# A change to a kernel

A Trainium2 kernel in Tile for eight cores. Each change is traced through the code before it is run; then its result is given, and at the end why.

## The inputs

From the reference program:

~~~python
kernel_name = 'mk_flamingo_gated_d1_seqx_r8_21f7b5'
~~~

The reference program's inputs, by name, type and shape, before any split over the cores:

~~~text
x: bfloat16 [64, 64, 256]
ctx_2048: bfloat16 [64, 64, 256]
g_xattn: bfloat16 [1]
g_ffn: bfloat16 [1]
L0_xattn_Wq: bfloat16 [256, 256]
L0_xattn_Wk: bfloat16 [256, 256]
L0_xattn_Wv: bfloat16 [256, 256]
L0_ffn_w_gate: bfloat16 [1024, 256]
L0_ffn_w_up: bfloat16 [1024, 256]
L0_ffn_w_down: bfloat16 [256, 1024]
~~~

## The kernel

This version passes the check below.

~~~python
import math
import ml_dtypes
import numpy as np
from concourse import bass_isa, mybir
from concourse.kernels.custom_comms.operand import get_peer_info
from concourse.libnrt import ArmIdentity
BF = mybir.dt.bfloat16
F32 = mybir.dt.float32
ALU = mybir.AluOpType
ACT = mybir.ActivationFunctionType
CORES = ("core_a", "core_b", "hbm")
N_ARMS = 128
def input_shard_spec():
    return {
        "x": (CORES, None, None),
        "ctx_2048": (CORES, None, None),
        "L0_ffn_w_gate": (CORES, None),
        "L0_ffn_w_up": (CORES, None),
        "L0_ffn_w_down": (None, CORES),
    }
def _constants():
    p = np.arange(128)
    ones8 = ((p[:, None] // 8) == (np.arange(32)[None, :] % 16)) * 0.125
    back = [(np.arange(128)[:, None] == 32 * r + (p[None, :] // 8)) for r in range(4)]
    masks = ((p[:, None] // 8) % 4) == np.arange(4)[None, :]
    return np.concatenate([ones8, masks, *back], axis=1).astype(ml_dtypes.bfloat16)
def kernel(tc, ins, outs):
    nc = tc.nc
    x_in, c_in, out = ins["x"], ins["ctx_2048"], outs[0]
    groups = [list(range(8))]
    pa_of = {ArmIdentity(k, n=N_ARMS).logical: ArmIdentity(k, n=N_ARMS).pa for k in range(N_ARMS)}
    with (
        tc.sbuf_pool(name="const", bufs=1) as cp,
        tc.sbuf_pool(name="work", bufs=1) as wp,
        tc.psum_pool(name="psB", bufs=7) as psB,
        tc.psum_pool(name="psW", bufs=1) as psW,
    ):
        def ps(shape, dt, name):
            return psB.tile(shape, dt, tag="B", name=name)
        wall = wp.tile([128, 8, 768], BF, name="wall")
        recv = wp.tile([128, 8, 4, 256], BF, name="recv")
        with tc.collective(replica_groups=groups, shared_outs=[wall[:], recv[:]], sems=4) as cc:
            x = wp.tile([128, 4, 256], BF, name="x")
            ctx = wp.tile([128, 4, 256], BF, name="ctx")
            wq = wp.tile([128, 2, 256], BF, name="wq")
            wkv = wp.tile([128, 2, 2, 256], BF, name="wkv")
            wgu = wp.tile([128, 2, 256], BF, name="wgu")
            wd = wp.tile([128, 2, 128], BF, name="wd")
            cons = cp.tile([128, 36 + 512], BF, name="cons")
            gg = cp.tile([128, 2], BF, name="gg")
            table = nc.inline_tensor(_constants(), name="own_consts")
            xr = x_in[:, :, :].rearrange("(t b) n d -> (b n) t d", b=2)
            cr = c_in[:, :, :].rearrange("(t b) n d -> (b n) t d", b=2)
            nc.scalar.preload_act_table_set("natural_log_exp_and_others")
            nc.sync.dma_start(x[:, 0:2, :], xr[:, 0:2, :])
            nc.scalar.dma_start(wkv[:, 0], ins["L0_xattn_Wk"][:, :].rearrange("(p two) i -> p two i", two=2))
            nc.sync.dma_start(wkv[:, 1], ins["L0_xattn_Wv"][:, :].rearrange("(p two) i -> p two i", two=2))
            nc.scalar.dma_start(ctx[:, 0:2, :], cr[:, 0:2, :])
            nc.sync.dma_start(wq[:], ins["L0_xattn_Wq"][:, :].rearrange("(o p) i -> p o i", p=128))
            nc.sync.dma_start(ctx[:, 2:4, :], cr[:, 2:4, :])
            nc.sync.dma_start(x[:, 2:4, :], xr[:, 2:4, :])
            nc.sync.dma_start(cons[:, 0:548], table[:, 0:548])
            nc.sync.dma_start(gg[:, 1:2], ins["g_ffn"][None, :].to_broadcast([128, 1]))
            nc.sync.dma_start(wgu[:, 0, :], ins["L0_ffn_w_gate"][:, :])
            nc.sync.dma_start(wgu[:, 1, :], ins["L0_ffn_w_up"][:, :])
            nc.sync.dma_start(wd[:], ins["L0_ffn_w_down"][:, :].rearrange("(o p) i -> p o i", p=128))
            nc.sync.dma_start(gg[:, 0:1], ins["g_xattn"][None, :].to_broadcast([128, 1]))
            zeros = cp.tile([128, 512], BF, name="zeros")
            nc.vector.memset(zeros[:], 0.0)
            ident = cp.tile([128, 128], BF, name="ident")
            nc.gpsimd.memset(ident[:], 1.0)
            nc.gpsimd.affine_select(out=ident[:], in_=ident[:], pattern=[[-1, 128]], compare_op=ALU.is_equal,
                                    fill=0.0, base=0, channel_multiplier=1)
            ident = ident[:]
            ones8 = cons[:, 0:32]
            ones_col = cp.tile([128, 1], BF, name="ones_col")
            nc.gpsimd.memset(ones_col[:], 1.0)
            ones_col = ones_col[:]
            euler = cp.tile([128, 1], F32, name="euler")
            negone = cp.tile([128, 1], F32, name="negone")
            back = [cons[:, 36 + r * 128 : 164 + r * 128] for r in range(4)]
            masks = cp.tile([128, 4], F32, name="masks")
            tg = cp.tile([128, 2], F32, name="tg")
            eps = cp.tile([128, 1], F32, name="eps")
            neghalf = cp.tile([128, 1], F32, name="neghalf")
            nc.gpsimd.memset(neghalf[:], -0.5)
            nc.gpsimd.memset(eps[0:64, :], 1e-6)
            nc.gpsimd.memset(eps[64:128, :], 1e-11)
            epsvar = cp.tile([128, 64], BF, name="epsvar")
            nc.gpsimd.memset(epsvar[:], 1e-6 / 256)
            epsvar = epsvar[:]
            vbt = wp.tile([128, 4, 32, 9], BF, name="vb")
            nc.gpsimd.memset(vbt[:], 1.0)
            nc.gpsimd.tensor_copy(masks[:], cons[:, 32:36])
            nc.gpsimd.memset(euler[:], math.e)
            nc.gpsimd.memset(negone[:], -1.0)
            steps = {}
            def step(f):
                steps[f.__name__.rstrip("_")] = f
                return f
            def move(eng, dst, src):
                (eng.copy if eng is nc.scalar else eng.tensor_copy)(dst, src)
            def scaled(eng, dst, src, col):
                if eng is nc.scalar:
                    eng.activation(dst, src, ACT.Copy, scale=col)
                else:
                    eng.tensor_scalar(dst, src, col, None, ALU.mult)
            def rsqrt(dst, src, e, tmp):
                nc.scalar.activation(tmp, src, ACT.Ln, bias=e)
                nc.scalar.activation(dst, tmp, ACT.Exp, scale=-0.5)
            def halves(h):
                return slice(h * 256, (h + 1) * 256)
            P = {}
            warm = psW.tile([128, 512], F32, name="warm")
            @step
            def fill(n):
                for c0 in range(0, n, 512):
                    c = min(512, n - c0)
                    nc.tensor.matmul(warm[:, 0:c], zeros[:, 0:128], zeros[:, 0:c], start=True, stop=True)
            st = wp.tile([128, 4, 6], F32, name="st")
            mv = wp.tile([128, 4, 2], F32, name="mv")
            xc_t = wp.tile([128, 4, 256], BF, name="xc")
            @step
            def bn(h):
                for t in (h * 2, h * 2 + 1):
                    nc.vector.bn_stats(st[:, t, :], x[:, t, :])
                for t in (h * 2, h * 2 + 1):
                    nc.vector.bn_aggr(mv[:, t, :], st[:, t, :])
            @step
            def xn(h):
                for t in (h * 2, h * 2 + 1):
                    nc.vector.tensor_scalar(xc_t[:, t, :], x[:, t, :], mv[:, t, 0:1], None, ALU.subtract)
            cTt = wp.tile([128, 2, 512], BF, name="cT")
            xTt = wp.tile([128, 2, 512], BF, name="xT")
            wT = {w: wp.tile([128, 2, 256], BF, name=w + "T") for w in ("wq", "wk", "wv")}
            def transposed(key, blocks):
                P[key] = pt = ps([128, 1024], BF, key)
                for i, b in enumerate(blocks):
                    nc.tensor.transpose(pt[:, i * 128 : (i + 1) * 128], b, ident)
            def token_blocks(src, h):
                return [src[:, t, ib * 128 : (ib + 1) * 128] for ib in range(2) for t in (h * 2, h * 2 + 1)]
            def weight_blocks(src):
                return [src(ob)[:, ib * 128 : (ib + 1) * 128] for ib in range(2) for ob in range(2)]
            def untile(key, dst, eng):
                move(eng, dst, P[key][:, 0:512].rearrange("p (a b) -> p a b", a=2))
            @step
            def tc_(h):
                transposed("tc%d" % h, token_blocks(ctx, h))
            @step
            def tx(h):
                transposed("tx%d" % h, token_blocks(xc_t, h))
            @step
            def cT(h, eng):
                untile("tc%d" % h, cTt[:, :, halves(h)], eng)
            @step
            def xT(h, eng):
                untile("tx%d" % h, xTt[:, :, halves(h)], eng)
            xsq = wp.tile([128, 2, 512], BF, name="xsq")
            @step
            def xq(h, eng):
                if eng is nc.scalar:
                    eng.activation(xsq[:, :, halves(h)], xTt[:, :, halves(h)], ACT.Square)
                else:
                    eng.tensor_tensor(xsq[:, :, halves(h)], xTt[:, :, halves(h)], xTt[:, :, halves(h)], ALU.mult)
            steps["twk"] = lambda: transposed("twk", weight_blocks(lambda ob: wkv[:, ob, 0, :]))
            steps["twv"] = lambda: transposed("twv", weight_blocks(lambda ob: wkv[:, ob, 1, :]))
            steps["twq"] = lambda: transposed("twq", weight_blocks(lambda ob: wq[:, ob, :]))
            steps["wkT"] = lambda eng: untile("twk", wT["wk"][:], eng)
            steps["wvT"] = lambda eng: untile("twv", wT["wv"][:], eng)
            steps["wqT"] = lambda eng: untile("twq", wT["wq"][:], eng)
            steps["tge"] = lambda: nc.scalar.activation(tg[:], gg[:], ACT.Exp, scale=2.0)
            def gate():
                nc.vector.tensor_scalar(tg[:], tg[:], 1.0, None, ALU.add)
                nc.vector.reciprocal(tg[:], tg[:])
                nc.vector.tensor_scalar(tg[:], tg[:], -2.0, 1.0, ALU.mult, ALU.add)
            steps["tg"] = gate
            mine = wp.tile([128, 768], BF, name="mine")
            @step
            def tf():
                P["tf"] = pt = ps([128, 1024], BF, "tffn")
                for wi in range(2):
                    for ib in range(2):
                        nc.tensor.transpose(pt[:, (wi * 2 + ib) * 128 : (wi * 2 + ib + 1) * 128],
                                            wgu[:, wi, ib * 128 : (ib + 1) * 128], ident)
                for o in range(2):
                    nc.tensor.transpose(pt[:, (4 + o) * 128 : (5 + o) * 128], wd[:, o, :], ident)
            @step
            def mi(eng):
                move(eng, mine[:, 0:512], P["tf"][:, 0:512])
                scaled(eng, mine[:, 512:768], P["tf"][:, 512:768], tg[:, 1:2])
            def share_weights():
                cc.remote_dma_broadcast_einops(wall[:], mine[:], remote_sem=cc.sems[0], repeat="R p f -> S p R f")
                cc.wait_inc(cc.sems[0], 16, acquire=[wall[:]])
            steps["wall"] = share_weights
            knt = wp.tile([128, 2, 512], BF, name="kn")
            qnt = wp.tile([128, 2, 512], BF, name="qn")
            qm = wp.tile([128, 2, 4, 512], BF, name="qm")
            raw = wp.tile([128, 2, 2, 512], BF, name="raw")
            sq = wp.tile([128, 2, 2, 512], BF, name="sq")
            lnq = wp.tile([128, 2, 256], F32, name="lnq")
            rstd_t = wp.tile([128, 2, 256], BF, name="rstd")
            for c, name in enumerate("kq"):
                def proj(h, c=c):
                    P[c, h] = p = ps([128, 512], F32, "kq")
                    w, rhs = ((wT["wk"], cTt), (wT["wq"], xTt))[c]
                    for ft in range(2):
                        for ib in range(2):
                            nc.tensor.matmul(p[:, ft * 256 : (ft + 1) * 256], w[:, ib, ft * 128 : (ft + 1) * 128],
                                             rhs[:, ib, halves(h)], start=ib == 0, stop=ib == 1)
                def square(h, c=c):
                    nc.scalar.activation(sq[:, h, c, :], P[c, h][:], ACT.Square)
                def keep(h, eng, c=c):
                    move(eng, raw[:, h, c, :], P[c, h][:])
                def headsums(h, c=c):
                    if ("ss", h) not in P:
                        P["ss", h] = ps([128, 256], F32, "ss")
                    ss = P["ss", h]
                    if c == 1:
                        for ib in range(2):
                            nc.tensor.matmul(ss[64:128, :], epsvar, xsq[:, ib, halves(h)], start=ib == 0, stop=False,
                                             skip_group_check=True)
                    for ft in range(2):
                        r0 = c * 64 + ft * 32
                        nc.tensor.matmul(ss[r0 : r0 + 32, :], ones8, sq[:, h, c, ft * 256 : (ft + 1) * 256],
                                         start=c == 0, stop=True, skip_group_check=True)
                def spread(h, c=c):
                    P["rb", c, h] = rb = ps([128, 512], F32, "rb")
                    for ft in range(2):
                        nc.tensor.matmul(rb[:, ft * 256 : (ft + 1) * 256], back[c * 2 + ft], rstd_t[:, h, :],
                                         start=True, stop=True)
                def normed(h, c=c):
                    nc.vector.tensor_tensor(
                        (knt, qnt)[c][:, :, halves(h)], raw[:, h, c, :].rearrange("p (f n) -> p f n", f=2),
                        P["rb", c, h][:].rearrange("p (f n) -> p f n", f=2), ALU.mult)
                for suffix, f in zip("psrhbn", (proj, square, keep, headsums, spread, normed)):
                    steps[name + suffix] = f
            @step
            def rstd(h):
                rsqrt(rstd_t[:, h, :], P["ss", h][:], eps[:], lnq[:, h, :])
            @step
            def m(h, j, eng):
                scaled(eng, qm[:, :, j, halves(h)], qnt[:, :, halves(h)], masks[:, j : j + 1])
            @step
            def pv(h):
                P["pv", h] = p = ps([128, 2, 256], F32, "pv")
                wv = wT["wv"]
                for t in range(2):
                    c0 = h * 256 + t * 128
                    for ib in range(2):
                        nc.tensor.matmul(p[:, t, 0:128], cTt[:, ib, c0 : c0 + 128], wv[:, ib, 0:128],
                                         start=ib == 0, stop=ib == 1)
                    for b in range(2):
                        for ib in range(2):
                            nc.tensor.matmul(p[(1 - b) * 64 : (2 - b) * 64, t, 128:256],
                                             cTt[:, ib, c0 + b * 64 : c0 + b * 64 + 64], wv[:, ib, 128:256],
                                             start=ib == 0, stop=ib == 1)
            @step
            def vb(t, eng):
                scaled(eng, vbt[:, t, :, 0:8], P["pv", t // 2][:, t % 2, :].rearrange("p (h d) -> p h d", d=8), tg[:, 0:1])
            ex = wp.tile([128, 4, 4, 4, 2, 64], BF, name="ex")
            on = wp.tile([128, 4, 256], BF, name="on")
            x2 = wp.tile([128, 4, 256], BF, name="x2")
            rec = wp.tile([128, 4, 32], F32, name="rec")
            @step
            def S(t, g):
                P["s", t, g] = ps([128, 512], F32, "s")
                scores_into(P["s", t, g], t, g)
            def scores_into(sp, t, g):
                for ft in range(2):
                    for b in range(2):
                        tok = slice(t * 128 + b * 64, t * 128 + b * 64 + 64)
                        r = (b + ft) % 2
                        nc.tensor.matmul(
                            sp[r * 64 : (r + 1) * 64, :].rearrange("p (j f n) -> p j f n", j=4, f=2)[:, :, ft, :],
                            knt[g * 32 : (g + 1) * 32, ft, tok], qm[g * 32 : (g + 1) * 32, ft, :, tok],
                            start=True, stop=True, skip_group_check=True)
            @step
            def E(t, g):
                nc.scalar.activation(ex[:, t, g].rearrange("p j f n -> p (j f n)"), P["s", t, g][:], ACT.Exp, scale=8.0**-0.5)
            @step
            def M(t, g):
                if g == 0:
                    P["po", t] = [ps([128, 16, 9], F32, "po") for _ in range(2)]
                attend(t, g)
            def attend(t, g):
                for j in range(4):
                    for ft in range(2):
                        i = g * 4 + j
                        for b in range(2):
                            r = (b + ft) % 2
                            rows = slice(r * 64, (r + 1) * 64)
                            nc.tensor.matmul(P["po", t][ft][b * 64 : (b + 1) * 64, i, :], ex[rows, t, g, j, ft, :],
                                             vbt[rows, t, ft * 16 + i, :], start=True, stop=True)
            @step
            def pr(t):
                for ft in range(2):
                    nc.vector.reciprocal(rec[:, t, ft * 16 : (ft + 1) * 16], P["po", t][ft][:, :, 8])
            @step
            def pn(t):
                for ft in range(2):
                    nc.vector.tensor_tensor(
                        on[:, t, ft * 128 : (ft + 1) * 128].rearrange("p (h d) -> p h d", d=8), P["po", t][ft][:, :, 0:8],
                        rec[:, t, ft * 16 : (ft + 1) * 16].unsqueeze(2).to_broadcast([128, 16, 8]), ALU.mult)
            steps["px"] = lambda t: nc.vector.tensor_tensor(x2[:, t, :], on[:, t, :], x[:, t, :], ALU.add)
            xmt = wp.tile([128, 4, 256], BF, name="xm")
            xn2 = wp.tile([128, 2, 512], BF, name="xn2")
            hid = wp.tile([128, 8, 512], BF, name="hid")
            res = wp.tile([128, 4, 256], BF, name="res")
            st2 = wp.tile([128, 4, 6], F32, name="st2")
            mv2 = wp.tile([128, 4, 2], F32, name="mv2")
            rs2 = wp.tile([128, 4], F32, name="rs2")
            act = wp.tile([128, 4, 2, 512], BF, name="act")
            steps["pb"] = lambda t: nc.vector.bn_stats(st2[:, t, :], x2[:, t, :])
            steps["pa"] = lambda t: nc.vector.bn_aggr(mv2[:, t, :], st2[:, t, :])
            steps["pe"] = lambda t: nc.vector.tensor_scalar(rs2[:, t : t + 1], mv2[:, t, 1:2], 1e-5, None, ALU.add)
            steps["pw"] = lambda t: nc.gpsimd.tensor_tensor(rs2[:, t : t + 1], rs2[:, t : t + 1], neghalf[:], ALU.pow)
            steps["xm"] = lambda t: nc.vector.tensor_scalar(
                xmt[:, t, :], x2[:, t, :], mv2[:, t, 0:1], rs2[:, t : t + 1], ALU.subtract, ALU.mult)
            @step
            def tm(t):
                P["tm", t] = ps([128, 2, 128], BF, "tm")
                flip(t)
            def flip(t):
                for ib in range(2):
                    nc.tensor.transpose(P["tm", t][:, ib, :], xmt[:, t, ib * 128 : (ib + 1) * 128], ident)
            steps["xt"] = lambda t: nc.vector.tensor_copy(xn2[:, :, t * 128 : (t + 1) * 128], P["tm", t][:])
            steps["tab"] = lambda: nc.scalar.preload_act_table_set("silu_and_others")
            def hidden(t, r, c):
                for k in range(4):
                    for ib in range(2):
                        c0 = c * 256 + ib * 128
                        nc.tensor.matmul(P["gu", c, t, r][:, k * 128 : (k + 1) * 128], wall[:, r * 4 + k, c0 : c0 + 128],
                                         xn2[:, ib, t * 128 : (t + 1) * 128], start=ib == 0, stop=ib == 1)
            for c, name in enumerate("GU"):
                def new_hidden(t, r, c=c):
                    P["gu", c, t, r] = ps([128, 512], F32, "gu")
                    hidden(t, r, c)
                steps[name] = new_hidden
            steps["L"] = lambda t, r: nc.scalar.activation(act[:, t, r, :], P["gu", 0, t, r][:], ACT.Silu)
            steps["H"] = lambda t, r: nc.vector.tensor_tensor(
                hid[:, r * 4 : r * 4 + 4, t * 128 : (t + 1) * 128], P["gu", 1, t, r][:].rearrange("p (k n) -> p k n", k=4),
                act[:, t, r, :].rearrange("p (k n) -> p k n", k=4), ALU.mult)
            @step
            def O(t):
                P["o", t] = p = ps([128, 256], F32, "pd")
                for o in range(8):
                    nc.tensor.matmul(p[:], hid[:, o, t * 128 : (t + 1) * 128], wall[:, o, 512:768], start=o == 0, stop=o == 7)
            steps["R"] = lambda t: nc.vector.tensor_tensor(res[:, t, :], P["o", t][:], x2[:, t, :], ALU.add)
            steps["send"] = lambda *tiles: send(1 + max(0, tiles[-1] - 1), list(tiles))
            squares, over = act[:, 0:2], act[:, 2, 0, :]
            count = wp.tile([128, 1], BF, name="count")
            flag = wp.tile([1, 1], mybir.dt.int32, name="flag")
            @step
            def fa(h, c):
                v = (knt, qnt)[c][:, :, halves(h)]
                nc.gpsimd.tensor_tensor(squares[:, h, c, :].rearrange("p (f n) -> p f n", f=2), v, v, ALU.mult)
            @step
            def fb():
                P["ms"] = p = ps([128, 512], F32, "ms")
                for h in range(2):
                    for c in range(2):
                        for ft in range(2):
                            r0 = c * 64 + ft * 32
                            nc.tensor.matmul(p[r0 : r0 + 32, halves(h)], ones8, squares[:, h, c, ft * 256 : (ft + 1) * 256],
                                             start=True, stop=True, skip_group_check=True)
            @step
            def fc():
                with nc.allow_low_precision("only whether the count is zero matters"):
                    nc.vector.tensor_scalar(over, P["ms"][:], 2.0, 0.0, ALU.is_gt, ALU.add, accum_out=count[:])
            @step
            def fp():
                P["count"] = p = ps([128, 8], F32, "count")
                nc.tensor.matmul(p[0:1, 0:1], count[:], ones_col, start=True, stop=True)
            @step
            def fd():
                nc.vector.tensor_copy(flag[:], P["count"][0:1, 0:1])
            @step
            def fl():
                P["bad"] = nc.values_load(
                    flag[0:1, 0:1], skip_runtime_bounds_check_because="it is only compared with 0",
                    engines=(mybir.EngineType.Pool,))
            g1 = wp.tile([128, 8192], F32, name="g1")
            g2 = wp.tile([128, 9216], F32, name="g2")
            g3 = wp.tile([128, 72, 2, 64], BF, name="g3")
            gk = wp.tile([128, 128], F32, name="gk")
            gv = wp.tile([128, 16, 9], F32, name="gv")
            gr = wp.tile([128, 8], F32, name="gr")
            gs = g1[:, 0:1024].rearrange("p (h n) -> p h n", n=64)
            gm = g2[:, 0:2048].rearrange("p (b h n) -> p b h n", b=2, n=64)
            gx = g2[:, 2048:4096].rearrange("p (b h n) -> p b h n", b=2, n=64)
            g1h = g1[:].bitcast(BF).rearrange("p (f n) -> p f n", n=128)
            g2h = g2[:].bitcast(BF)[:, 0:16384].rearrange("p (f n) -> p f n", n=128)
            bands = [slice(0, 64), slice(64, 128)]
            def fold(ap, w):
                while w > 1:
                    w //= 2
                    nc.gpsimd.tensor_tensor(ap[:, :, 0:w], ap[:, :, 0:w], ap[:, :, w : 2 * w], ALU.add)
            def on_every_partition(src):
                nc.gpsimd.tensor_tensor(g1h, ident.unsqueeze(2).to_broadcast([128, 128, 128]),
                                        src.unsqueeze(1).to_broadcast([128, 128, 128]), ALU.mult)
                nc.gpsimd.partition_all_reduce(g2h, g1h, 128, bass_isa.ReduceOp.add)
            def diagonal(ap, n):
                nc.gpsimd.tensor_tensor(ap, ap, ident.unsqueeze(1).to_broadcast([128, n, 128]), ALU.mult)
                fold(ap, 128)
            def attend_again(t, ft):
                tok = slice(t * 128, t * 128 + 128)
                on_every_partition(knt[:, ft, tok])
                diagonal(g2h, 128)
                nc.gpsimd.tensor_copy(gk[:], g2h[:, :, 0])
                on_every_partition(qnt[:, ft, tok])
                for b, rows in enumerate(bands):
                    nc.gpsimd.tensor_tensor(
                        g1[rows, 0:8192].rearrange("p (f n) -> p f n", n=64), g2h[rows, :, b * 64 : b * 64 + 64],
                        gk[rows, :].unsqueeze(2).to_broadcast([64, 128, 64]), ALU.mult)
                g4 = g1[:, 0:8192].rearrange("p (h d n) -> p h d n", d=8, n=64)
                fold(g4, 8)
                nc.gpsimd.memset(gx, -3e38)
                for b, rows in enumerate(bands):
                    nc.gpsimd.tensor_copy(gx[rows, b], g4[rows, :, 0, :])
                nc.gpsimd.partition_all_reduce(gm, gx, 128, bass_isa.ReduceOp.max)
                for b, rows in enumerate(bands):
                    nc.gpsimd.tensor_tensor(gs[rows], gx[rows, b], gm[rows, b], ALU.subtract)
                flat = g1[:, 0:1024]
                nc.gpsimd.tensor_scalar(flat, flat, 8.0**-0.5, None, ALU.mult)
                nc.gpsimd.tensor_tensor(flat, euler[:].to_broadcast([128, 1024]), flat, ALU.pow)
                v = vbt[:, t, 0:16, :]
                if ft == 1:
                    for rows, other in zip(bands, bands[::-1]):
                        nc.gpsimd.tensor_copy(gv[rows], vbt[other, t, 16:32, :])
                    v = gv[:]
                for hh in range(2):
                    h8 = slice(hh * 8, hh * 8 + 8)
                    for b, rows in enumerate(bands):
                        nc.gpsimd.tensor_tensor(
                            g3[rows, :, b, :].rearrange("p (h d) n -> p h d n", d=9),
                            gs[rows, h8, :].unsqueeze(2).to_broadcast([64, 8, 9, 64]),
                            v[rows, h8, :].unsqueeze(3).to_broadcast([64, 8, 9, 64]), ALU.mult)
                    nc.gpsimd.partition_all_reduce(g2[:], g3[:].rearrange("p f b n -> p (f b n)"), 128, bass_isa.ReduceOp.add)
                    o3 = g2[:].rearrange("p (f n) -> p f n", n=128)
                    diagonal(o3, 72)
                    o4 = o3[:, :, 0].rearrange("p (h d) -> p h d", d=9)
                    nc.gpsimd.tensor_tensor(gr[:], o4[:, :, 8], negone[:].to_broadcast([128, 8]), ALU.pow)
                    nc.gpsimd.tensor_tensor(
                        on[:, t, ft * 128 + hh * 64 : ft * 128 + hh * 64 + 64].rearrange("p (h d) -> p h d", d=8),
                        o4[:, :, 0:8], gr[:].unsqueeze(2).to_broadcast([128, 8, 8]), ALU.mult)
            @step
            def guard(h):
                with tc.If(P["bad"] > 0):
                    nc.gpsimd.memset(g3[:], 0.0)
                    for t in range(2 * h, 2 * h + 2):
                        for ft in range(2):
                            attend_again(t, ft)
                    pair = slice(2 * h, 2 * h + 2)
                    w = g1[:, 0:512].rearrange("p (t i) -> p t i", t=2)
                    nc.gpsimd.tensor_tensor(x2[:, pair, :], on[:, pair, :], x[:, pair, :], ALU.add)
                    nc.gpsimd.tensor_copy(w, x2[:, pair, :])
                    fold(w, 256)
                    nc.gpsimd.tensor_scalar(mv2[:, pair, 0], w[:, :, 0], 1.0 / 256, None, ALU.mult)
                    nc.gpsimd.tensor_tensor(w, x2[:, pair, :], mv2[:, pair, 0:1].to_broadcast([128, 2, 256]), ALU.subtract)
                    nc.gpsimd.tensor_tensor(w, w, w, ALU.mult)
                    fold(w, 256)
                    nc.gpsimd.tensor_scalar(rs2[:, pair], w[:, :, 0], 1.0 / 256, 1e-5, ALU.mult, ALU.add)
            orr = out[:, :, :].rearrange("(r t b) n d -> (b n) r t d", r=8, b=2)
            first = [True]
            def send(sem, tiles):
                hs = slice(tiles[0], tiles[-1] + 1)
                for arm in tc.SwitchCoreId([mybir.EngineType.Pool, mybir.EngineType.SP], n=N_ARMS):
                    rank = arm.logical % 8
                    if rank != 0:
                        peer = get_peer_info(arm.pa, pa_of[arm.logical - rank])
                        cc.remote_dma(
                            recv[:, rank, hs, :], res[:, hs, :], remote_sem=cc.sems[sem],
                            pid=peer.peer_pid, routing_id=peer.peer_routing_id, dma_engine_mask=peer.peer_dma_mask)
                    else:
                        total = sum(
                            bin(get_peer_info(pa_of[arm.logical + r], arm.pa).peer_dma_mask).count("1") for r in range(1, 8))
                        cc.wait_inc(cc.sems[sem], total, acquire=[recv[:, :, hs, :]])
                        nc.sync.dma_start(orr[:, 0, hs, :], res[:, hs, :])
                        for t in tiles:
                            nc.sync.dma_start(orr[:, 1:8, t, :], recv[:, 1:8, t, :])
            V, A = nc.vector, nc.scalar
            E = mybir.EngineType
            order = """
                fill:3072 bn0 xn0 twk tc0 twq cT0.V tx0 wkT.A wqT.A bn1 tc1 kp0 cT1.V twv xT0.A qp0 xn1 xq0.V kp1 ks0
                wvT.V qs0 tx1 xT1.V kh0 tge qh0 ks1 rstd0 pv0 qp1 tg xq1.V kr0.V vb1.V vb0.V qb0 kh1 qr0.A kb0 qn0 qs1
                kr1.A qr1.A kn0 m03.V tf m02.V qh1 m01.V pv1 m00.V rstd1 qb1 S00 mi.V S01 kb1 fa01 E00 qn1 kn1 fill:512
                S11 S02 m12.V S03 fa00 m13.V fa11 E01 S10 m11.V M00 E02 M01 fill:128 M02 S12 E03 E10 wall E11 M03 m10.V
                vb2.V fa10 S30 E12 pr0 S13 pn0 fb M10 E13 E30 M11 fc px0 M12 M13 fp S32 S20 S31 vb3.V pb0 fd fl pr1 E32
                fill:512 pn1 E31 S33 M30 S21 pa0 px1 E33 S23 S22 M31 pe0 pb1 pa1 M32 pe1 guard0 pw0 pw1 E20 M33 xm0 tm0
                pr3 xt0 xm1 E21 pn3 px3 M20 E22 M21 M22 G01 E23 M23 G00 tm1 pr2 pb3 pn2 tab pa3 px2 L01 xt1 U01 G10 pb2
                U00 pe3 L00 G11 pa2 U10 pe2 guard1 H01 pw3 H00 xm3 L10 L11 pw2 xm2 U11 O0 H10 H11 tm3 R0 O1 tm2 xt3 G30
                G31 R1 send01 xt2 G21 L30 L31 L21 U31 U30 H31 G20 L20 H30 U21 U20 H21 H20 O3 O2 R3 send3 R2 send2
            """
            with tc.manual_schedule(engines={E.PE, E.Activation, E.DVE}):
                for step in order.split():
                    name, _, where = step.partition(".")
                    name, _, cols = name.partition(":")
                    head = name.rstrip("0123456789")
                    idx = [int(c) for c in name[len(head) :]]
                    args = idx + ([{"V": V, "A": A}[where]] if where else []) + ([int(cols)] if cols else [])
                    steps[head](*args)
~~~

## The check

Each version is built for the chip and then run in the instruction-level simulator with its race detector on. The run must end, and the outputs must be finite and agree with the reference within bounds. A version can fail by a data race, a semaphore race, a deadlock, NaN or inf, wrong values, a read of memory that it has not written, or a refusal by the build. The simulator fills memory that was never written with NaN and refuses most reads of bytes that still belong to an earlier tile. Tile gives a tile its slot at its first write; tiles of one tag take their slots in the order in which the code first writes them, while other ready work may be reordered; a deadlock over slots is found when the kernel is built.

## Change 1, to the kernel above

~~~diff
--- before.py
+++ after.py
@@ -483,9 +483,9 @@
             order = """
                 fill:3072 bn0 xn0 twk tc0 twq cT0.V tx0 wkT.A wqT.A bn1 tc1 kp0 cT1.V twv xT0.A qp0 xn1 xq0.V kp1 ks0
                 wvT.V qs0 tx1 xT1.V kh0 tge qh0 ks1 rstd0 pv0 qp1 tg xq1.V kr0.V vb1.V vb0.V qb0 kh1 qr0.A kb0 qn0 qs1
-                kr1.A qr1.A kn0 m03.V tf m02.V qh1 m01.V pv1 m00.V rstd1 qb1 S00 mi.V S01 kb1 fa01 E00 qn1 kn1 fill:512
+                kr1.A qr1.A kn0 m03.V tf m02.V qh1 m01.V pv1 m00.V S00 S01 rstd1 qb1 mi.V kb1 fa01 E00 qn1 kn1 fill:512
                 S11 S02 m12.V S03 fa00 m13.V fa11 E01 S10 m11.V M00 E02 M01 fill:128 M02 S12 E03 E10 wall E11 M03 m10.V
-                vb2.V fa10 S30 E12 pr0 S13 pn0 fb M10 E13 E30 M11 fc px0 M12 M13 fp S32 S20 S31 vb3.V pb0 fd fl pr1 E32
+                vb2.V fa10 S30 E12 pr0 S13 pn0 vb3.V fb M10 E13 E30 M11 fc px0 M12 M13 fp S32 S20 S31 pb0 fd fl pr1 E32
                 fill:512 pn1 E31 S33 M30 S21 pa0 px1 E33 S23 S22 M31 pe0 pb1 pa1 M32 pe1 guard0 pw0 pw1 E20 M33 xm0 tm0
                 pr3 xt0 xm1 E21 pn3 px3 M20 E22 M21 M22 G01 E23 M23 G00 tm1 pr2 pb3 pn2 tab pa3 px2 L01 xt1 U01 G10 pb2
                 U00 pe3 L00 G11 pa2 U10 pe2 guard1 H01 pw3 H00 xm3 L10 L11 pw2 xm2 U11 O0 H10 H11 tm3 R0 O1 tm2 xt3 G30
~~~

### Trace

1. The diff, hunk by hunk.
 - First line pair of `order`: `S00 S01` move from after `qb1` to before `rstd1 qb1`, and `mi.V` now directly follows `qb1`. Touched: tag "B" of pool `psB` (7 slots), tiles `s` of (0,0) and (0,1), `qb1`'s `rb`, `ss1`; reads of `knt`, `qm`.
 - Second line pair: `vb3.V` moves from after `S31` to after `pn0`, before `fb`. Touched: read of `P["pv", 1][:, 1]`, write of `vbt[:, 3, :, 0:8]`, release of the `pv1` tile.
 - No shape, index, semaphore or pool size changes.

2. Are the operands of `S00` and `S01` written before the new place? `scores_into(sp, 0, g)` reads `knt[g*32:(g+1)*32, ft, tok]` and `qm[..., ft, :, tok]` with tok in 0:64 and 64:128. Both lie in `halves(0)` = 0:256. `kn0` writes knt there; `m03 m02 m01 m00` write all four j there. All five stand before `S00` in the text, and `m00.V` comes right before it. Nothing from half 1 (`rstd1`, `qb1`, `qn1`) is read, so the operands exist.

3. Do the engine queues close a cycle through `S00`?
 - PE: `kb0 tf qh1 pv1 S00 S01 qb1 kb1 fill:512 S11 ...`.
 - ACT: `rstd0 qr0 qs1 kr1 qr1 rstd1 E00 E01 ...`.
 - DVE: `qn0 kn0 m03 m02 m01 m00 mi qn1 kn1 m12 ...`.
 PE at `S00` waits for DVE's `m00`, which needs `qn0` and the masks. `qn0` needs `qb0`, ahead on PE. `rstd1` needs `qh1`, also ahead on PE. `E00` follows `rstd1` on ACT as before. Every wait points to earlier entries.

4. Slots of tag "B". The first writes run: 15 `ss1`, 16 `kb0`, 17 `tf`, 18 `pv1`, then 19 `S00`, 20 `S01`, 21 `qb1`, 22 `kb1`, 23 `S11`, 24 `S02`. Can `S00` or `S01` starve `qb1`?
 - At `S01` the tiles that may still be live are `ss1`, `tf`, `pv1`, `S00`: with `S01`, five. Older ones go without later PE work: `qp1` by `qr1.A`, `qb0` by `qn0`, `kb0` by `kn0`.
 - At `qb1`, `rstd1` must have run for its operand, so `ss1` is free. Live: `tf`, `pv1`, `S00`, `S01`, `qb1` = 5.
 - At `kb1`: 6 with `tf`, and `mi.V` frees that behind `m00`, needing only `tf` and `tg`.
 - `S11`: `pv1 S00 S01 qb1 kb1 S11` = 6 after `mi`. `S02`: 7, and `E00`, `qn1`, `kn1` all free slots independently of it. From here the first-write order is the old one, so no starvation arises.

5. Could early scores disturb PSUM state? `ss1` accumulates with `start=False` in its own bank; `S00` and `S01` have their own. The Trainium skill (PSUM) gives the zero region as one bank times the written quadrants, so clearing does not reach `ss1`. `qh1` also precedes both on PE, and that page states that matmuls complete in program order. Each score matmul is `start=True, stop=True`, leaving nothing to accumulate.

6. `vb3.V` early: is `pv1` complete, and is `tg` ready? `pv1` stands far ahead on PE and waits for `wvT` and `cT1`; `vb2.V` already reads the same tile before. `tg` is set by the `tg` step before `vb1`. The `nc.gpsimd.memset(vbt[:], 1.0)` is an early Pool write that Tile orders before vb3 as an overlapping write.

7. Does `vb3` in front of `fc` block DVE? DVE becomes `vb2 pr0 pn0 vb3 fc px0 pb0`. `vb3` waits on nothing after `pn0`, and `fc` needs `fb fa10`, neither of which waits for `vb3`. Slots at `fb`: po0 (two, freed by `pn0`), `pv1` (freed by `vb3`), `S12`, `S30`, `S13`, `ms`: 7 even with none freed. `M10` then wants two: `pn0` returns both po0 slots, and now `vb3` a third. Previously `pv1` was held past `fc`, so pressure falls.

8. Readers of `vbt[:, 3]`: `M30`–`M33` and the guarded `attend_again` for t=3, all later in the text; `gv`'s copy too. No earlier reader of those bytes exists, so no overwrite hazard appears.

9. Weighing: the riskiest new access is the early slot claim of `S00`/`S01` ahead of `qb1`, closed by `rstd1` preceding `E00` on ACT and needing from PE only `kh1` and `qh1`, with 5 of 7 slots held. Values are unchanged, since every operand has the same writer before its read. The forecast is a pass.

Verdict before the run: it passes the check (chance of passing: 94 in 100).

### Result

The version passed the check.

## Why change 1 passed

A near version read memory that it had not written, or went out of bounds:

~~~text
concourse.bass_interp.WorkerFailure: Worker process crashed during simulation: 1 (exit code 1), 2 (exit code 1), 3 (exit code 1), 4 (exit code 1), 5 (exit code 1), 6 (exit code 1), 7 (exit code 1), 8 (exit code 1)
Worker 1 raised RuntimeError: Attempt to read data for sbuf tensor qm_169 (id: 39) accessed memory that's partially uninitialized
(The other workers' errors are in this exception's `raised`, and on stderr.)
~~~

From that version to this one:

~~~diff
--- before.py
+++ after.py
@@ -484,5 +484,5 @@
                 fill:3072 bn0 xn0 twk tc0 twq cT0.V tx0 wkT.A wqT.A bn1 tc1 kp0 cT1.V twv xT0.A qp0 xn1 xq0.V kp1 ks0
                 wvT.V qs0 tx1 xT1.V kh0 tge qh0 ks1 rstd0 pv0 qp1 tg xq1.V kr0.V vb1.V vb0.V qb0 kh1 qr0.A kb0 qn0 qs1
-                kr1.A qr1.A kn0 m03.V tf m02.V qh1 m01.V pv1 S00 S01 m00.V rstd1 qb1 mi.V kb1 fa01 E00 qn1 kn1 fill:512
+                kr1.A qr1.A kn0 m03.V tf m02.V qh1 m01.V pv1 m00.V S00 S01 rstd1 qb1 mi.V kb1 fa01 E00 qn1 kn1 fill:512
                 S11 S02 m12.V S03 fa00 m13.V fa11 E01 S10 m11.V M00 E02 M01 fill:128 M02 S12 E03 E10 wall E11 M03 m10.V
                 vb2.V fa10 S30 E12 pr0 S13 pn0 vb3.V fb M10 E13 E30 M11 fc px0 M12 M13 fp S32 S20 S31 pb0 fd fl pr1 E32
~~~

The deciding place is the operand `qm` of the moved scores. `scores_into` reads `qm[g * 32 : (g + 1) * 32, ft, :, tok]`, all four `j` at once, and for t=0 `tok` lies inside `halves(0)`. Each `m` step fills only one `j`: `m03 m02 m01 m00` write 3, 2, 1, 0. So `S00` may be placed only after the last of them. Here it reads `m01.V pv1 m00.V S00 S01`, and `kn0`, which fills `knt`, comes earlier still.

The near version differs only in `pv1 S00 S01 m00.V`. Its scores are issued in the program before any write to the `j=0` quarter, so no earlier write exists for Tile to order them after. The message says `qm_169` was "partially uninitialized", which fits three written quarters and one unwritten; the reader is likely `S00`, as the message names only the tensor. The rule, that the text order defines which write a read depends on, follows from the code and this message.

Nothing else breaks. From PE, `rstd1` needs only `kh1` and `qh1`, both ahead of `S00`. Tag "B" then holds `ss1`, `tf`, `pv1`, `S00`, `S01`, and until `kr1.A` and `qr1.A` have run also the tiles of `kp1` and `qp1`: at most seven of seven slots, and those two copies need no later PE work. `vb3.V` follows `pv1` and `tg`, and `M30` reads it later.

On a chip. No chip run of this version is shown, and a pass in the simulator leaves that open.

The trace in hindsight. Step 2 decided it: it named `m00.V` as the step right before `S00` and checked all four j, which is the fact the near version's failure confirms. Step 9 instead ranked the slot claim as riskiest; that closes too.

Step 7 is false in "7 even with none freed": `S10` and `S11` are left out. With `E10` and `E11` still to run, the tiles are two po0, `pv1`, `S10`, `S11`, `S12`, `S30`, `S13` and `ms`, nine. The later ones then wait for those exponentials or for `pn0` and `vb3`, none of which needs anything from `fb`, so the conclusion stands.

Step 4's count of five at `S01` is also too low: the tiles of `kp1` and `qp1` may still wait for `kr1.A` and `qr1.A`, which nothing orders before `S01`, and step 9 repeats the five. With them it is seven, which still fits, and both copies run without later PE work.

The pass settles the slot and queue doubts of steps 3, 4 and 7 for the build and the simulator.

To carry over. When a step in a hand-ordered schedule is moved earlier, list every partial write that together fills its operand, here one per `j`, and check that the last of them still stands before the read in the text.
